# A change to a kernel

A Trainium2 kernel in raw Bass. Each change is traced through the code before it is run; then its result is given, and at the end why.

## The inputs

From the reference program:

~~~python
kernel_name = 'mk_seq_postln_d1_jaxref_r8_ddb7d6'
~~~

The reference program's inputs, by name, type and shape:

~~~text
L0_attn_x: float32 [2, 1024, 128]
L0_attn_norm_m_w: float32 [128]
L0_attn_in_proj_w: float32 [512, 128]
L0_attn_conv_w: float32 [256, 1, 4]
L0_attn_conv_b: float32 [256]
L0_attn_x_proj_w: float32 [33, 256]
L0_attn_dt_w: float32 [256, 1]
L0_attn_dt_b: float32 [256]
L0_attn_A_log: float32 [256, 16]
L0_attn_D_skip: float32 [256]
L0_attn_out_proj_w: float32 [128, 256]
L0_attn_norm_attn_w: float32 [128]
L0_attn_q_w: float32 [128, 128]
L0_attn_k_w: float32 [64, 128]
L0_attn_v_w: float32 [64, 128]
L0_attn_o_w: float32 [128, 128]
L0_attn_norm_ffn_w: float32 [128]
L0_attn_gate_w: float32 [341, 128]
L0_attn_up_w: float32 [341, 128]
L0_attn_down_w: float32 [128, 341]
L0_ffn_w1: float32 [128, 512]
L0_ffn_b1: float32 [512]
L0_ffn_w2: float32 [512, 128]
L0_ffn_b2: float32 [128]
~~~

## The kernel

This version passes the check below.

~~~python
import concourse.bass as bass
from concourse import mybir
from contextlib import ExitStack
BATCH, SEQ, D = 2, 1024, 128
DI, NSTATE, DCONV = 256, 16, 4
HEADS, KV, HD = 4, 2, 32
FFN, MLP = 341, 512
CT = 512
NC = SEQ // CT
NH = DI // 128
NS, DS = 4, 32
NG, DG = NSTATE // NS, DI // DS
QT = SEQ // 128
FM = [128, 128, FFN - 256]
MM = MLP // 128
EPS_RMS, EPS_LN = 1e-6, 1e-5
W_COLS = {"in": 512, "xp": 2 * 33, "out": 256, "q": 128, "k": 64, "v": 64, "o": 128, "gate": FFN,
          "up": FFN, "down": 384, "w1": 512, "w2": 512, "nm": 1, "na": 1, "nf": 1, "cb": 2, "dtw": 2,
          "dtb": 2, "dsk": 2, "b1": 4, "alog": 32}
C_COLS = {"ident": 128, "center": 128, "mean": 128, "selD": 128, "selB": 128, "selC": 128, "sum": 32,
          "mask": 128, "ones": 128}
def offsets(cols):
    at, out = 0, {}
    for name, n in cols.items():
        out[name] = (at, n)
        at += n
    return out, at
W_AT, W_ALL = offsets(W_COLS)
C_AT, C_ALL = offsets(C_COLS)
SIGNALS = {
    "square_ready": 8, "meansq_ready": 8, "log_ready": 8, "rstd_ready": 8, "xn_ready": 2,
    "inproj_ready": 8, "tanh_ready": 8, "gated_ready": 8,
    "xproj_ready": 2, "bc_ready": 2, "dtpre_ready": 4, "abs_ready": 2, "expabs_ready": 2, "log1p_ready": 2,
    "u_ready": 2, "resid_ready": 2, "relulog_ready": 2, "delta_ready": 2, "du_ready": 2,
    "rep_ready": 16, "b_stored": 8, "c_stored": 8,
    "drep_ready": 16, "durep_ready": 16, "decay_ready": 64, "drive_ready": 64, "state_ready": 64,
    "hc_ready": 64, "carry_ready": 32, "hc_summed": 64, "yskip_ready": 4, "y_ready": 4,
    "outproj_ready": 2, "h1_ready": 2, "xn2_ready": 2, "qk_ready": 2, "v_ready": 2, "qk_stored": 2, "v_stored": 2,
    "scores_ready": 32, "max_ready": 32, "probs_ready": 32, "rden_ready": 32, "probsn_ready": 32,
    "pt_ready": 36, "pt_even_stored": 18, "pt_odd_stored": 18, "pv_ready": 36, "attn_stored": 8,
    "oproj_ready": 2, "h2_ready": 2, "xn3_ready": 2,
    "gateup_ready": 6, "gtanh_ready": 6, "gsilu_ready": 6, "swiglu_ready": 6,
    "down_ready": 2, "h3_ready": 2, "sum_ready": 2, "centered_ready": 2, "ln1_ready": 2,
    "mlp_ready": 8, "gelu_ready": 8, "mlpout_ready": 2, "stats_ready": 8, "meanvar_ready": 8,
    "logvar_ready": 1, "rstd2_ready": 1, "out_ready": 1,
}
def build(nc, x, wts, cst, convw, b2, out):
    fp32, bf16 = mybir.dt.float32, mybir.dt.bfloat16
    ALU, ACT, AX = mybir.AluOpType, mybir.ActivationFunctionType, mybir.AxisListType
    LN_EXP = "natural_log_exp_and_others"
    ctx = ExitStack()
    with ctx:
        def sb(name, shape, dt=fp32):
            return ctx.enter_context(nc.sbuf_tensor(name, shape, dt))
        def sem(name):
            return ctx.enter_context(nc.semaphore(name))
        w_sb = sb("w_sb", [128, W_ALL])
        c_sb = sb("c_sb", [128, C_ALL])
        def W(name, a=0, b=None):
            at, n = W_AT[name]
            return w_sb[:, at + a:at + (n if b is None else b)]
        def C(name):
            at, n = C_AT[name]
            return c_sb[:, at:at + n]
        b2_sb = sb("b2_sb", [1, D])
        win_sb = sb("win_sb", [128, 2 * DI])
        wconv_sb = sb("wconv_sb", [128, DCONV, DI])
        wbc_sb = sb("wbc_sb", [128, NH, 4, 32])
        wdt_sb = sb("wdt_sb", [128, NH, 128])
        wout_sb = sb("wout_sb", [128, NH, D])
        wq_sb = sb("wq_sb", [128, D])
        wk_sb = sb("wk_sb", [128, HEADS, HD])
        wv_sb = sb("wv_sb", [128, KV * HD])
        wgate_sb = sb("wgate_sb", [128, FFN])
        wup_sb = sb("wup_sb", [128, FFN])
        wdown_sb = sb("wdown_sb", [128, 3, D])
        a_sb = sb("a_sb", [128, DG * NG])
        cbh_sb = sb("cbh_sb", [128, NH])
        dskh_sb = sb("dskh_sb", [128, NH])
        identb = sb("identb", [128, 128], bf16)
        maskb = sb("maskb", [128, 128], bf16)
        eps_sb = sb("eps_sb", [128, 2])
        x_sb = sb("x_sb", [128, SEQ])
        sq_sb = sb("sq_sb", [128, NC, CT])
        log_sb = sb("log_sb", [128, NC, CT])
        rstd_sb = sb("rstd_sb", [128, NC, CT])
        xn_sb = sb("xn_sb", [128, DCONV - 1 + SEQ])
        xs_sb = sb("xs_sb", [128, NC, NH, CT])
        zs_sb = sb("zs_sb", [128, NC, NH, CT])
        bc_sb = sb("bc_sb", [128, NC, CT])
        dt_sb = sb("dt_sb", [128, NC, NH, CT])
        e_sb = sb("e_sb", [128, NC, NH, CT])
        l_sb = sb("l_sb", [128, NC, NH, CT])
        delta_sb = sb("delta_sb", [128, NC, NH, CT])
        du_sb = sb("du_sb", [128, NC, NH, CT])
        brep_sb = sb("brep_sb", [128, NC, NG, CT])
        crep_sb = sb("crep_sb", [128, NC, NG, CT])
        NDEC, NDRV, NST, NHC = 6, 4, 4, 4
        decay_sb = sb("decay_sb", [128, NDEC, CT])
        drive_sb = sb("drive_sb", [128, NDRV, CT])
        state_sb = sb("state_sb", [128, NST, CT])
        hc_sb = sb("hc_sb", [128, NHC, CT])
        carry_sb = sb("carry_sb", [128, DG * NG])
        y_sb = dt_sb
        convw_sb = decay_sb[:, 0:2, :].rearrange("p a t -> p (a t)").rearrange("p (j d) -> p j d", j=DCONV)
        v_sb, th_sb = drive_sb, state_sb
        u_sb, r_sb = hc_sb[:, 0:2, :], hc_sb[:, 2:4, :]
        pt_sb = decay_sb[:, 0:2, :]
        out_sb = decay_sb[:, 2:4, :].rearrange("p a t -> p (a t)").rearrange("p (t d) -> p t d", t=QT)
        h1_sb = zs_sb[:, 0, :, :].rearrange("p a t -> p (a t)")
        xn2_sb = e_sb[:, 0, :, :].rearrange("p a t -> p (a t)")
        q_sb = e_sb[:, 1, :, :].rearrange("p a t -> p (a t)")
        k_sb = l_sb[:, 0, :, :].rearrange("p a t -> p (a t)")
        vt_sb = sb("vt_sb", [128, QT, KV * HD])
        probs_sb = [brep_sb[:, :, :, :].rearrange("p c g t -> p (c g t)"),
                    crep_sb[:, :, :, :].rearrange("p c g t -> p (c g t)")]
        negmax_sb = sb("negmax_sb", [128, QT * HEADS])
        den_sb = sb("den_sb", [128, QT * HEADS])
        rden_sb = sb("rden_sb", [128, QT * HEADS])
        attn_sb = l_sb[:, 1, :, :].rearrange("p a t -> p (a t)")
        h2_sb = du_sb[:, 0, :, :].rearrange("p a t -> p (a t)")
        swi_sb = brep_sb[:, :, 0:3, :]
        s_sb = delta_sb[:, 0, :, :]
        ln1_sb = delta_sb[:, 1, :, :]
        gelu_sb = crep_sb
        stats_sb = sb("stats_sb", [128, QT, 6])
        mv_sb = sb("mv_sb", [128, QT, 2])
        lv_sb = sb("lv_sb", [128, QT])
        spare_sb = sb("spare_sb", [128, 1])
        rs2_sb = sb("rs2_sb", [128, QT])
        ps = ctx.enter_context(nc.psum_tensor("ps", [128, 8 * CT], fp32))
        def bank(k, a=0, b=CT, rows=slice(0, 128)):
            return ps[rows, k * CT + a:k * CT + b]
        loaded = sem("loaded")
        x_loaded = sem("x_loaded")
        out_stored = sem("out_stored")
        setup_dve = sem("setup_dve")
        setup_act = sem("setup_act")
        setup_pool = sem("setup_pool")
        S = {name: sem(name) for name in SIGNALS}
        def turns(b):
            def wait(eng, name, k):
                eng.wait_ge(S[name], b * SIGNALS[name] + k)
            return wait
        block = ctx.enter_context(nc.Block())
        N_SETUP_DVE = 17
        @block.sync
        def _(sp):
            sp.dma_start(c_sb[:, :], cst).then_inc(loaded, 16)
            sp.dma_start(w_sb[:, :], wts).then_inc(loaded, 16)
            sp.dma_start(convw_sb[:, :, :].rearrange("p j d -> p (j d)"),
                         convw.to_broadcast([128, DCONV * DI])).then_inc(loaded, 16)
            sp.dma_start(b2_sb[:, :], b2).then_inc(loaded, 16)
            with sp.Fori(0, BATCH) as b:
                wait = turns(b)
                wait(sp, "sum_ready", 0)
                sp.dma_start(x_sb[:, :], x[:, bass.ds(b * SEQ, SEQ)]).then_inc(x_loaded, 16)
                wait(sp, "out_ready", 1)
                sp.dma_start(out[:, bass.ds(b * QT, QT), :], out_sb[:, :, :]).then_inc(out_stored, 16)
            sp.wait_ge(out_stored, 16 * BATCH)
        @block.gpsimd
        def _(pool):
            nc.gpsimd.memset(xn_sb[:, 0:DCONV - 1], 0.0)
            nc.gpsimd.memset(eps_sb[:, 0:1], EPS_RMS)
            nc.gpsimd.memset(eps_sb[:, 1:2], EPS_LN).then_inc(setup_pool, 1)
            with pool.Fori(0, BATCH) as b:
                wait = turns(b)
                for c in range(NC):
                    wait(pool, "delta_ready", c + 1)
                    nc.gpsimd.tensor_tensor(du_sb[:, c, :, :], delta_sb[:, c, :, :], xs_sb[:, c, :, :],
                                            ALU.mult).then_inc(S["du_ready"], 1)
                for i in range(64):
                    c, ng = i // 32, (i // 2) % 4
                    wait(pool, "state_ready", i + 1)
                    if ng == 0 and i % 32 == 0:
                        wait(pool, "c_stored", 4 * c + 4)
                    if i >= NHC:
                        wait(pool, "hc_summed", i - NHC + 1)
                    nc.gpsimd.tensor_tensor(hc_sb[:, i % NHC, :], state_sb[:, i % NST, :], crep_sb[:, c, ng, :],
                                            ALU.mult).then_inc(S["hc_ready"], 1)
        @block.scalar
        def _(act):
            act.wait_ge(loaded, 64)
            act.preload_act_table_set(LN_EXP)
            nc.scalar.activation(a_sb[:, :], W("alog"), ACT.Exp).then_inc(setup_act, 1)
            act.wait_ge(setup_pool, 1)
            def squares(src, k):
                nc.scalar.activation(sq_sb[:, k % 2, :], src, ACT.Square).then_inc(S["square_ready"], 1)
            def rstd(wait, k, eps):
                wait(act, "meansq_ready", k + 1)
                nc.scalar.activation(log_sb[:, k % 2, :], bank(6 + k % 2), ACT.Ln,
                                     bias=eps_sb[:, eps:eps + 1]).then_inc(S["log_ready"], 1)
                wait(act, "log_ready", k + 1)
                nc.scalar.activation(rstd_sb[:, k % 2, :], log_sb[:, k % 2, :], ACT.Exp,
                                     scale=-0.5).then_inc(S["rstd_ready"], 1)
            with act.Fori(0, BATCH) as b:
                wait = turns(b)
                act.preload_act_table_set(LN_EXP)
                act.wait_ge(x_loaded, 16 * b + 16)
                for c in range(NC):
                    squares(x_sb[:, c * CT:(c + 1) * CT], c)
                for c in range(NC):
                    rstd(wait, c, 0)
                act.preload_act_table_set("exp_and_others")
                act.wait_ge(setup_dve, N_SETUP_DVE)
                for u in range(8):
                    half = u % 2
                    wait(act, "inproj_ready", u + 1)
                    if u >= 4:
                        wait(act, "gated_ready", u - 3)
                    if u % 4 < 2:
                        nc.scalar.activation(v_sb[:, u % 4, :], bank(u % 4), ACT.Identity,
                                             bias=W("cb", half, half + 1))
                        nc.scalar.activation(th_sb[:, u % 4, :], bank(u % 4), ACT.Tanh, scale=0.5,
                                             bias=cbh_sb[:, half:half + 1]).then_inc(S["tanh_ready"], 1)
                    else:
                        nc.scalar.activation(th_sb[:, u % 4, :], bank(u % 4), ACT.Tanh,
                                             scale=0.5).then_inc(S["tanh_ready"], 1)
                act.preload_act_table_set(LN_EXP)
                for c in range(NC):
                    wait(act, "xproj_ready", c + 1)
                    nc.scalar.activation(bc_sb[:, c, :], bank(6), ACT.Copy).then_inc(S["bc_ready"], 1)
                    wait(act, "dtpre_ready", 2 * c + 2)
                    nc.scalar.activation(l_sb[:, c, :, :], dt_sb[:, c, :, :], ACT.Abs).then_inc(S["abs_ready"], 1)
                    for g in range(NG):
                        wait(act, "rep_ready", 8 * c + g + 1)
                        nc.scalar.activation(brep_sb[:, c, g, :], bank(g), ACT.Copy).then_inc(S["b_stored"], 1)
                    wait(act, "abs_ready", c + 1)
                    nc.scalar.activation(e_sb[:, c, :, :], l_sb[:, c, :, :], ACT.Exp,
                                         scale=-1.0).then_inc(S["expabs_ready"], 1)
                    wait(act, "expabs_ready", c + 1)
                    nc.scalar.activation(l_sb[:, c, :, :], e_sb[:, c, :, :], ACT.Ln,
                                         bias=C("ones")[:, 0:1]).then_inc(S["log1p_ready"], 1)
                for i in range(64):
                    s, pr = i % 2, (i // 8) % 4
                    ng = (i // 2) % 4
                    if ng == 0:
                        wait(act, "drep_ready", 2 * (i // 8) + s + 1)
                    if i >= NDEC:
                        wait(act, "state_ready", i - NDEC + 1)
                    col = (2 * pr + s) * NG + ng
                    nc.scalar.activation(decay_sb[:, i % NDEC, :], bank(s), ACT.Exp,
                                         scale=a_sb[:, col:col + 1]).then_inc(S["decay_ready"], 1)
                for c in range(NC):
                    wait(act, "h1_ready", c + 1)
                    squares(h1_sb[:, c * CT:(c + 1) * CT], 2 + c)
                    rstd(wait, 2 + c, 0)
                for c in range(NC):
                    wait(act, "qk_ready", c + 1)
                    nc.scalar.activation(q_sb[:, c * CT:(c + 1) * CT], bank(2 * c), ACT.Copy)
                    nc.scalar.activation(k_sb[:, c * CT:(c + 1) * CT], bank(2 * c + 1),
                                         ACT.Copy).then_inc(S["qk_stored"], 1)
                def transposed(t):
                    wait(act, "pt_ready", t + 1)
                    if t >= 2:
                        wait(act, "pv_ready", t - 1)
                    nc.scalar.activation(pt_sb[:, t % 2, :], bank(4 + t % 2),
                                         ACT.Copy).then_inc(S["pt_even_stored"], 1)
                for i in range(QT + 1):
                    for h in range(HEADS):
                        if i < QT:
                            n = i * HEADS + h
                            K = (i + 1) * 128
                            wait(act, "max_ready", n + 1)
                            nc.scalar.activation(probs_sb[i % 2][:, h * SEQ:h * SEQ + K],
                                                 ps[:, (h % 2) * 2 * CT:(h % 2) * 2 * CT + K], ACT.Exp,
                                                 bias=negmax_sb[:, n:n + 1],
                                                 accum_out=den_sb[:, n:n + 1]).then_inc(S["probs_ready"], 1)
                        for t in tiles_of(i - 1, h):
                            if t % 2 == 0:
                                transposed(t)
                    if i >= 1:
                        wait(act, "pv_ready", first_tile(i))
                        nc.scalar.activation(attn_sb[:, (i - 1) * 128:i * 128],
                                             bank(6 + (i - 1) % 2, 0, 128),
                                             ACT.Copy).then_inc(S["attn_stored"], 1)
                for c in range(NC):
                    wait(act, "h2_ready", c + 1)
                    squares(h2_sb[:, c * CT:(c + 1) * CT], 4 + c)
                    rstd(wait, 4 + c, 0)
                act.preload_act_table_set("exp_and_others")
                for u in range(6):
                    rows = slice(0, FM[u % 3])
                    wait(act, "gateup_ready", u + 1)
                    if u >= 4:
                        wait(act, "gsilu_ready", u - 3)
                    nc.scalar.activation(th_sb[rows, u % 4, :], bank(2 * (u % 2), rows=rows), ACT.Tanh,
                                         scale=0.5).then_inc(S["gtanh_ready"], 1)
                act.preload_act_table_set(LN_EXP)
                for c in range(NC):
                    wait(act, "centered_ready", c + 1)
                    squares(bank(4 + c), 6 + c)
                for c in range(NC):
                    rstd(wait, 6 + c, 1)
                for u in range(8):
                    m = u % MM
                    wait(act, "mlp_ready", u + 1)
                    nc.scalar.activation(gelu_sb[:, u // MM, m, :], bank(u % 4), ACT.Gelu,
                                         bias=W("b1", m, m + 1)).then_inc(S["gelu_ready"], 1)
                act.preload_act_table_set(LN_EXP)
                wait(act, "meanvar_ready", 8)
                nc.scalar.activation(lv_sb[:, :], mv_sb[:, :, 1], ACT.Ln,
                                     bias=eps_sb[:, 1:2]).then_inc(S["logvar_ready"], 1)
                wait(act, "logvar_ready", 1)
                nc.scalar.activation(rs2_sb[:, :], lv_sb[:, :], ACT.Exp,
                                     scale=-0.5).then_inc(S["rstd2_ready"], 1)
        @block.vector
        def _(dve):
            dve.wait_ge(loaded, 64)
            n_setup = [0]
            def done(ins):
                n_setup[0] += 1
                ins.then_inc(setup_dve, 1)
            done(nc.vector.tensor_scalar(win_sb[:, :], W("in"), W("nm"), None, ALU.mult))
            done(nc.vector.tensor_scalar(wbc_sb[:, :, :, :],
                                         W("xp").rearrange("p (h n) -> p h n", h=NH)[:, :, 0:32]
                                         .rearrange("p h (a n) -> p h a n", a=1).to_broadcast([128, NH, 4, 32]),
                                         0.5, None, ALU.mult))
            for h in range(NH):
                done(nc.vector.tensor_scalar(wdt_sb[:, h, :], W("xp", 33 * h + 32, 33 * h + 33)
                                             .to_broadcast([128, 128]), 0.5, None, ALU.mult))
            done(nc.vector.tensor_scalar(wout_sb[:, :, :].rearrange("p h n -> p (h n)"), W("out"), 0.5, None,
                                         ALU.mult))
            done(nc.vector.tensor_scalar(wq_sb[:, :], W("q"), W("na"), float(HD) ** -0.5, ALU.mult, ALU.mult))
            done(nc.vector.tensor_scalar(wk_sb[:, :, :].rearrange("p (k r) d -> p k r d", k=KV),
                                         W("k").rearrange("p (k a d) -> p k a d", k=KV, a=1)
                                         .to_broadcast([128, KV, HEADS // KV, HD]),
                                         W("na"), None, ALU.mult))
            done(nc.vector.tensor_scalar(wv_sb[:, :], W("v"), W("na"), None, ALU.mult))
            done(nc.vector.tensor_scalar(wgate_sb[:, :], W("gate"), W("nf"), None, ALU.mult))
            done(nc.vector.tensor_scalar(wup_sb[:, :], W("up"), W("nf"), None, ALU.mult))
            done(nc.vector.tensor_scalar(wdown_sb[:, :, :].rearrange("p h n -> p (h n)"), W("down"), 0.5, None,
                                         ALU.mult))
            done(nc.vector.tensor_scalar(cbh_sb[:, :], W("cb"), 0.5, None, ALU.mult))
            done(nc.vector.tensor_scalar(dskh_sb[:, :], W("dsk"), 0.5, None, ALU.mult))
            done(nc.vector.tensor_copy(identb[:, :], C("ident")))
            done(nc.vector.tensor_copy(maskb[:, :], C("mask")))
            dve.wait_ge(setup_act, 1)
            done(nc.vector.tensor_scalar(a_sb[:, :], a_sb[:, :], -1.0, None, ALU.mult))
            dve.wait_ge(setup_dve, n_setup[0])
            for j in range(DCONV):
                last = nc.vector.tensor_tensor(wconv_sb[:, j, :], win_sb[:, 0:DI], convw_sb[:, j, :], ALU.mult)
            done(last)
            assert n_setup[0] == N_SETUP_DVE
            dve.wait_ge(setup_pool, 1)
            with dve.Fori(0, BATCH) as b:
                wait = turns(b)
                dve.wait_ge(x_loaded, 16 * b + 16)
                for c in range(NC):
                    wait(dve, "rstd_ready", c + 1)
                    nc.vector.tensor_tensor(xn_sb[:, DCONV - 1 + c * CT:DCONV - 1 + (c + 1) * CT],
                                            x_sb[:, c * CT:(c + 1) * CT], rstd_sb[:, c, :],
                                            ALU.mult).then_inc(S["xn_ready"], 1)
                for u in range(8):
                    c, half = u // 4, u % 2
                    wait(dve, "tanh_ready", u + 1)
                    src = v_sb[:, u % 4, :] if u % 4 < 2 else bank(u % 4)
                    dst = xs_sb if u % 4 < 2 else zs_sb
                    nc.vector.scalar_tensor_tensor(out=dst[:, c, half, :], in0=th_sb[:, u % 4, :], scalar=1.0, in1=src,
                                                   op0=ALU.add, op1=ALU.mult).then_inc(S["gated_ready"], 1)
                for c in range(NC):
                    wait(dve, "xproj_ready", c + 1)
                    for h in range(NH):
                        nc.vector.tensor_scalar(dt_sb[:, c, h, :], bank(7), W("dtw", h, h + 1), W("dtb", h, h + 1),
                                                ALU.mult, ALU.add).then_inc(S["dtpre_ready"], 1)
                    for g in range(NG):
                        wait(dve, "rep_ready", 8 * c + 4 + g + 1)
                        nc.vector.tensor_copy(crep_sb[:, c, g, :], bank(g)).then_inc(S["c_stored"], 1)
                    wait(dve, "expabs_ready", c + 1)
                    nc.vector.tensor_scalar(u_sb[:, :, :], e_sb[:, c, :, :], 1.0, None,
                                            ALU.add).then_inc(S["u_ready"], 1)
                    wait(dve, "u_ready", c + 1)
                    nc.vector.scalar_tensor_tensor(out=r_sb[:, :, :], in0=u_sb[:, :, :], scalar=-1.0,
                                                   in1=e_sb[:, c, :, :], op0=ALU.add,
                                                   op1=ALU.subtract).then_inc(S["resid_ready"], 1)
                    wait(dve, "log1p_ready", c + 1)
                    nc.vector.scalar_tensor_tensor(out=delta_sb[:, c, :, :], in0=dt_sb[:, c, :, :], scalar=0.0,
                                                   in1=l_sb[:, c, :, :], op0=ALU.max,
                                                   op1=ALU.add).then_inc(S["relulog_ready"], 1)
                    wait(dve, "relulog_ready", c + 1)
                    nc.vector.tensor_tensor(delta_sb[:, c, :, :], delta_sb[:, c, :, :], r_sb[:, :, :],
                                            ALU.subtract).then_inc(S["delta_ready"], 1)
                def drive(i):
                    c, s, ng = i // 32, i % 2, (i // 2) % 4
                    if ng == 0:
                        wait(dve, "durep_ready", 2 * (i // 8) + s + 1)
                    if i % 32 == 0:
                        wait(dve, "b_stored", 4 * c + 4)
                    if i >= NDRV:
                        wait(dve, "state_ready", i - NDRV + 1)
                    nc.vector.tensor_tensor(drive_sb[:, i % NDRV, :], bank(2 + s), brep_sb[:, c, ng, :],
                                            ALU.mult).then_inc(S["drive_ready"], 1)
                def finish_y(k):
                    c, h = k // NH, k % NH
                    wait(dve, "hc_summed", 16 * (k + 1))
                    nc.vector.scalar_tensor_tensor(out=y_sb[:, c, h, :], in0=xs_sb[:, c, h, :],
                                                   scalar=dskh_sb[:, h:h + 1], in1=bank(4 + h), op0=ALU.mult,
                                                   op1=ALU.add).then_inc(S["yskip_ready"], 1)
                    wait(dve, "yskip_ready", k + 1)
                    nc.vector.tensor_tensor(y_sb[:, c, h, :], y_sb[:, c, h, :], zs_sb[:, c, h, :],
                                            ALU.mult).then_inc(S["y_ready"], 1)
                drive(0)
                drive(1)
                for i in range(64):
                    c, tile = i // 32, i % 32
                    if i + 2 < 64:
                        drive(i + 2)
                    wait(dve, "decay_ready", i + 1)
                    wait(dve, "drive_ready", i + 1)
                    if i >= NST:
                        wait(dve, "hc_ready", i - NST + 1)
                    if c:
                        wait(dve, "carry_ready", tile + 1)
                    nc.vector.tensor_tensor_scan(state_sb[:, i % NST, :], decay_sb[:, i % NDEC, :],
                                                 drive_sb[:, i % NDRV, :], carry_sb[:, tile:tile + 1] if c else 0.0,
                                                 ALU.mult, ALU.add).then_inc(S["state_ready"], 1)
                    if c == 0:
                        wait(dve, "state_ready", i + 1)
                        nc.vector.tensor_copy(carry_sb[:, tile:tile + 1],
                                              state_sb[:, i % NST, CT - 1:CT]).then_inc(S["carry_ready"], 1)
                    if i % 16 == 5 and i > 16:
                        finish_y(i // 16 - 1)
                finish_y(3)
                for c in range(NC):
                    wait(dve, "outproj_ready", c + 1)
                    nc.vector.tensor_tensor(h1_sb[:, c * CT:(c + 1) * CT], x_sb[:, c * CT:(c + 1) * CT], bank(c),
                                            ALU.add).then_inc(S["h1_ready"], 1)
                for c in range(NC):
                    wait(dve, "rstd_ready", 2 + c + 1)
                    nc.vector.tensor_tensor(xn2_sb[:, c * CT:(c + 1) * CT], h1_sb[:, c * CT:(c + 1) * CT],
                                            rstd_sb[:, c, :], ALU.mult).then_inc(S["xn2_ready"], 1)
                for c in range(NC):
                    wait(dve, "v_ready", c + 1)
                    nc.vector.tensor_copy(vt_sb[:, 4 * c:4 * c + 4, :].rearrange("p a n -> p (a n)"),
                                          bank(4 + c, 0, 256)).then_inc(S["v_stored"], 1)
                def transposed(t):
                    wait(dve, "pt_ready", t + 1)
                    if t >= 2:
                        wait(dve, "pv_ready", t - 1)
                    nc.vector.tensor_copy(pt_sb[:, t % 2, :], bank(4 + t % 2)).then_inc(S["pt_odd_stored"], 1)
                for i in range(QT + 1):
                    for h in range(HEADS + 1):
                        if i < QT and h < HEADS:
                            n = i * HEADS + h
                            K = (i + 1) * 128
                            wait(dve, "scores_ready", n + 1)
                            nc.vector.tensor_reduce(negmax_sb[:, n:n + 1],
                                                    ps[:, (h % 2) * 2 * CT:(h % 2) * 2 * CT + K], AX.X, ALU.max,
                                                    negate=True).then_inc(S["max_ready"], 1)
                        if h < HEADS:
                            for t in tiles_of(i - 1, h):
                                if t % 2:
                                    transposed(t)
                        if i < QT and h >= 1:
                            n = i * HEADS + h - 1
                            K = (i + 1) * 128
                            wait(dve, "probs_ready", n + 1)
                            nc.vector.reciprocal(rden_sb[:, n:n + 1], den_sb[:, n:n + 1]).then_inc(S["rden_ready"], 1)
                            wait(dve, "rden_ready", n + 1)
                            p = probs_sb[i % 2][:, (h - 1) * SEQ:(h - 1) * SEQ + K]
                            nc.vector.tensor_scalar(p, p, rden_sb[:, n:n + 1], None,
                                                    ALU.mult).then_inc(S["probsn_ready"], 1)
                for c in range(NC):
                    wait(dve, "oproj_ready", c + 1)
                    nc.vector.tensor_tensor(h2_sb[:, c * CT:(c + 1) * CT], h1_sb[:, c * CT:(c + 1) * CT], bank(c),
                                            ALU.add).then_inc(S["h2_ready"], 1)
                for c in range(NC):
                    wait(dve, "rstd_ready", 4 + c + 1)
                    nc.vector.tensor_tensor(xn2_sb[:, c * CT:(c + 1) * CT], h2_sb[:, c * CT:(c + 1) * CT],
                                            rstd_sb[:, c, :], ALU.mult).then_inc(S["xn3_ready"], 1)
                for u in range(6):
                    c, m = u // 3, u % 3
                    rows = slice(0, FM[m])
                    wait(dve, "gtanh_ready", u + 1)
                    nc.vector.scalar_tensor_tensor(out=v_sb[rows, u % 4, :], in0=th_sb[rows, u % 4, :], scalar=1.0,
                                                   in1=bank(2 * (u % 2), rows=rows), op0=ALU.add,
                                                   op1=ALU.mult).then_inc(S["gsilu_ready"], 1)
                    wait(dve, "gsilu_ready", u + 1)
                    nc.vector.tensor_tensor(swi_sb[rows, c, m, :], v_sb[rows, u % 4, :],
                                            bank(2 * (u % 2) + 1, rows=rows), ALU.mult).then_inc(S["swiglu_ready"], 1)
                for c in range(NC):
                    wait(dve, "down_ready", c + 1)
                    nc.vector.tensor_tensor(s_sb[:, c, :], h2_sb[:, c * CT:(c + 1) * CT], bank(6 + c),
                                            ALU.add).then_inc(S["h3_ready"], 1)
                    wait(dve, "h3_ready", c + 1)
                    nc.vector.tensor_tensor(s_sb[:, c, :], s_sb[:, c, :], x_sb[:, c * CT:(c + 1) * CT],
                                            ALU.add).then_inc(S["sum_ready"], 1)
                for c in range(NC):
                    wait(dve, "rstd_ready", 6 + c + 1)
                    nc.vector.tensor_tensor(ln1_sb[:, c, :], rstd_sb[:, c, :], bank(4 + c),
                                            ALU.mult).then_inc(S["ln1_ready"], 1)
                for t in range(QT):
                    wait(dve, "mlpout_ready", t // 4 + 1)
                    nc.vector.bn_stats(stats_sb[:, t, :], bank(6 + t // 4, (t % 4) * 128, (t % 4) * 128 + 128)
                                       ).then_inc(S["stats_ready"], 1)
                wait(dve, "stats_ready", QT)
                nc.vector.memset(spare_sb[:, :], 0.0)
                for t in range(QT):
                    nc.vector.bn_aggr(mv_sb[:, t, :], stats_sb[:, t, :]).then_inc(S["meanvar_ready"], 1)
                wait(dve, "rstd2_ready", 1)
                wait(dve, "meanvar_ready", 8)
                dve.wait_ge(out_stored, 16 * b)
                for t in range(QT):
                    last = nc.vector.tensor_scalar(out_sb[:, t, :],
                                                   bank(6 + t // 4, (t % 4) * 128, (t % 4) * 128 + 128),
                                                   mv_sb[:, t, 0:1], rs2_sb[:, t:t + 1], ALU.subtract, ALU.mult)
                last.then_inc(S["out_ready"], 1)
        @block.tensor
        def _(pe):
            mm = nc.tensor.matmul
            def meansq(wait, k):
                wait(pe, "square_ready", k + 1)
                mm(bank(6 + k % 2), C("mean"), sq_sb[:, k % 2, :], start=True,
                   stop=True).then_inc(S["meansq_ready"], 1)
            pe.wait_ge(loaded, 64)
            pe.wait_ge(setup_dve, N_SETUP_DVE)
            with pe.Fori(0, BATCH) as b:
                wait = turns(b)
                for c in range(NC):
                    meansq(wait, c)
                for u in range(8):
                    c, half = u // 4, u % 2
                    wait(pe, "xn_ready", c + 1)
                    if u >= 4:
                        wait(pe, "gated_ready", u - 3)
                    if u % 4 < 2:
                        for j in range(DCONV):
                            last = mm(bank(u % 4), wconv_sb[:, j, half * 128:(half + 1) * 128],
                                      xn_sb[:, c * CT + j:c * CT + j + CT], start=(j == 0), stop=(j == DCONV - 1))
                    else:
                        last = mm(bank(u % 4), win_sb[:, DI + half * 128:DI + (half + 1) * 128],
                                  xn_sb[:, DCONV - 1 + c * CT:DCONV - 1 + (c + 1) * CT], start=True, stop=True)
                    last.then_inc(S["inproj_ready"], 1)
                for c in range(NC):
                    wait(pe, "gated_ready", 4 * c + 2)
                    if c:
                        wait(pe, "bc_ready", c)
                        wait(pe, "dtpre_ready", 2 * c)
                    for h in range(NH):
                        mm(bank(6), wbc_sb[:, h, :, :].rearrange("p a n -> p (a n)"), xs_sb[:, c, h, :],
                           start=(h == 0), stop=(h == NH - 1))
                    for h in range(NH):
                        last = mm(bank(7), wdt_sb[:, h, :], xs_sb[:, c, h, :], start=(h == 0), stop=(h == NH - 1))
                    last.then_inc(S["xproj_ready"], 1)
                    wait(pe, "bc_ready", c + 1)
                    for g in range(NG):
                        if c:
                            wait(pe, "c_stored", 4 * (c - 1) + g + 1)
                        else:
                            wait(pe, "gated_ready", 5 + g)
                        mm(bank(g), C("selB")[32 * g:32 * g + 32, :], bc_sb[32 * g:32 * g + 32, c, :], start=True,
                           stop=True).then_inc(S["rep_ready"], 1)
                    for g in range(NG):
                        wait(pe, "b_stored", 4 * c + g + 1)
                        mm(bank(g), C("selC")[32 * g:32 * g + 32, :], bc_sb[32 * g:32 * g + 32, c, :], start=True,
                           stop=True).then_inc(S["rep_ready"], 1)
                def spread(p):
                    c = p // 4
                    for s in range(2):
                        dg = 2 * (p % 4) + s
                        h, j = dg // 4, dg % 4
                        rows = slice(32 * j, 32 * j + 32)
                        if p == 0:
                            wait(pe, "c_stored", 8)
                            wait(pe, "du_ready", 1)
                        else:
                            wait(pe, "drive_ready", 8 * p - 1 + s)
                        if p == 4 and s == 0:
                            wait(pe, "du_ready", 2)
                        mm(bank(2 + s), C("selD")[rows, :], du_sb[rows, c, h, :], start=True,
                           stop=True).then_inc(S["durep_ready"], 1)
                        if p:
                            wait(pe, "decay_ready", 8 * p - 1 + s)
                        mm(bank(s), C("selD")[rows, :], delta_sb[rows, c, h, :], start=True,
                           stop=True).then_inc(S["drep_ready"], 1)
                spread(0)
                for i in range(64):
                    c, pr, ng, s = i // 32, (i // 8) % 4, (i // 2) % 4, i % 2
                    dg = 2 * pr + s
                    h, j = dg // 4, dg % 4
                    if i % 8 == 4 and i + 8 < 64 + 4:
                        spread(i // 8 + 1)
                    if c and pr % 2 == 0 and ng == 0:
                        wait(pe, "yskip_ready", NH * (c - 1) + h + 1)
                    wait(pe, "hc_ready", i + 1)
                    mm(bank(4 + h, rows=slice(32 * j, 32 * j + 32)), C("sum"), hc_sb[:, i % NHC, :],
                       start=(ng == 0), stop=(ng == NG - 1)).then_inc(S["hc_summed"], 1)
                for c in range(NC):
                    for h in range(NH):
                        wait(pe, "y_ready", NH * c + h + 1)
                        last = mm(bank(c), wout_sb[:, h, :], y_sb[:, c, h, :], start=(h == 0), stop=(h == NH - 1))
                    last.then_inc(S["outproj_ready"], 1)
                for c in range(NC):
                    meansq(wait, 2 + c)
                for c in range(NC):
                    wait(pe, "xn2_ready", c + 1)
                    xn2 = xn2_sb[:, c * CT:(c + 1) * CT]
                    wait(pe, "h1_ready", 2)
                    mm(bank(2 * c), wq_sb[:, :], xn2, start=True, stop=True)
                    mm(bank(2 * c + 1), wk_sb[:, :, :].rearrange("p a n -> p (a n)"), xn2, start=True,
                       stop=True).then_inc(S["qk_ready"], 1)
                    for t in range(4):
                        last = mm(bank(4 + c, 64 * t, 64 * t + 64), xn2[:, t * 128:(t + 1) * 128], wv_sb[:, :],
                                  start=True, stop=True)
                    last.then_inc(S["v_ready"], 1)
                def scores(i, h):
                    n = i * HEADS + h
                    rows = slice(32 * h, 32 * h + 32)
                    wait(pe, "qk_stored", NC)
                    if n >= 2:
                        wait(pe, "probs_ready", n - 1)
                    for k0 in range(0, (i + 1) * 128, CT):
                        k1 = min(k0 + CT, (i + 1) * 128)
                        diag = k1 == (i + 1) * 128
                        last = mm(bank(2 * (h % 2) + k0 // CT, 0, k1 - k0), q_sb[rows, i * 128:(i + 1) * 128],
                                  k_sb[rows, k0:k1], start=True, stop=not diag)
                    last = mm(bank(2 * (h % 2) + k0 // CT, k1 - k0 - 128, k1 - k0), identb[:, :], maskb[:, :],
                              start=False, stop=True)
                    last.then_inc(S["scores_ready"], 1)
                STORED = ("pt_even_stored", "pt_odd_stored")
                def transpose(t):
                    i, j = tile_at(t)
                    wait(pe, "probsn_ready", (i + 1) * HEADS)
                    if t >= 2:
                        wait(pe, STORED[t % 2], t // 2)
                    elif t == 0:
                        wait(pe, "v_stored", 1)
                    else:
                        wait(pe, "v_stored", 2)
                    for h in range(HEADS):
                        last = nc.tensor.transpose(bank(4 + t % 2, h * 128, (h + 1) * 128),
                                                   probs_sb[i % 2][:, h * SEQ + j * 128:h * SEQ + (j + 1) * 128],
                                                   C("ident"))
                    last.then_inc(S["pt_ready"], 1)
                def weighted(t):
                    i, j = tile_at(t)
                    wait(pe, STORED[t % 2], t // 2 + 1)
                    if j == 0 and i >= 2:
                        wait(pe, "attn_stored", i - 1)
                    for h in range(HEADS):
                        kv = h // (HEADS // KV)
                        last = mm(bank(6 + i % 2, 0, 128, rows=slice(32 * h, 32 * h + 32)),
                                  vt_sb[:, j, kv * HD:(kv + 1) * HD], pt_sb[:, t % 2, h * 128:(h + 1) * 128],
                                  start=(j == 0), stop=(j == i))
                    last.then_inc(S["pv_ready"], 1)
                for i in range(QT + 1):
                    for h in range(HEADS):
                        if i < QT:
                            scores(i, h)
                        for t in tiles_of(i - 1, h):
                            transpose(t)
                            if t > first_tile(i - 1):
                                weighted(t - 1)
                    if i >= 1:
                        weighted(first_tile(i) - 1)
                for c in range(NC):
                    wait(pe, "attn_stored", 4 * c + 4)
                    wait(pe, "probs_ready", 32)
                    mm(bank(c), W("o"), attn_sb[:, c * CT:(c + 1) * CT], start=True,
                       stop=True).then_inc(S["oproj_ready"], 1)
                for c in range(NC):
                    meansq(wait, 4 + c)
                for u in range(6):
                    c, m = u // 3, u % 3
                    rows = slice(0, FM[m])
                    wait(pe, "xn3_ready", c + 1)
                    wait(pe, "h2_ready", 2)
                    if u >= 2:
                        wait(pe, "swiglu_ready", u - 1)
                    xn3 = xn2_sb[:, c * CT:(c + 1) * CT]
                    mm(bank(2 * (u % 2), rows=rows), wgate_sb[:, m * 128:m * 128 + FM[m]], xn3, start=True, stop=True)
                    mm(bank(2 * (u % 2) + 1, rows=rows), wup_sb[:, m * 128:m * 128 + FM[m]], xn3, start=True,
                       stop=True).then_inc(S["gateup_ready"], 1)
                for c in range(NC):
                    for m in range(3):
                        wait(pe, "swiglu_ready", 3 * c + m + 1)
                        last = mm(bank(6 + c), wdown_sb[0:FM[m], m, :], swi_sb[0:FM[m], c, m, :], start=(m == 0),
                                  stop=(m == 2))
                    last.then_inc(S["down_ready"], 1)
                for c in range(NC):
                    wait(pe, "sum_ready", c + 1)
                    mm(bank(4 + c), C("center"), s_sb[:, c, :], start=True,
                       stop=True).then_inc(S["centered_ready"], 1)
                for c in range(NC):
                    meansq(wait, 6 + c)
                for u in range(8):
                    c, m = u // MM, u % MM
                    wait(pe, "ln1_ready", c + 1)
                    if u >= 4:
                        wait(pe, "gelu_ready", u - 3)
                    mm(bank(u % 4), W("w1", m * 128, (m + 1) * 128), ln1_sb[:, c, :], start=True,
                       stop=True).then_inc(S["mlp_ready"], 1)
                for c in range(NC):
                    wait(pe, "gelu_ready", MM * (c + 1))
                    for t in range(4):
                        o = bank(6 + c, t * 128, (t + 1) * 128)
                        mm(o, ln1_sb[:, c, t * 128:(t + 1) * 128], C("ident"), start=True, stop=False)
                        mm(o, C("ones")[0:1, :], b2_sb[:, :], start=False, stop=False)
                        for m in range(MM):
                            last = mm(o, gelu_sb[:, c, m, t * 128:(t + 1) * 128], W("w2", m * 128, (m + 1) * 128),
                                      start=False, stop=(m == MM - 1))
                    last.then_inc(S["mlpout_ready"], 1)
def first_tile(i):
    return i * (i + 1) // 2
def tile_at(t):
    i = 0
    while first_tile(i + 1) <= t:
        i += 1
    return i, t - first_tile(i)
def tiles_of(i, quarter):
    if i < 0:
        return range(0)
    n = i + 1
    a, b = n * quarter // 4, n * (quarter + 1) // 4
    return range(first_tile(i) + a, first_tile(i) + b)
def kernel(**inputs):
    import numpy as np
    import concourse.bacc as bacc
    from concourse.bass_utils import run_bass_kernel_spmd
    f = {k.replace("L0_", ""): np.asarray(v) for k, v in inputs.items()}
    def halves(a, n):
        return a.reshape(n, 128, -1).transpose(1, 0, 2).reshape(128, -1)
    down = np.zeros((384, D), np.float32)
    down[:FFN] = f["attn_down_w"].T
    alog = f["attn_A_log"].reshape(DG, DS, NG, NS).transpose(3, 1, 0, 2).reshape(128, DG * NG)
    parts = {
        "in": f["attn_in_proj_w"].T, "xp": halves(f["attn_x_proj_w"].T, 2), "out": halves(f["attn_out_proj_w"].T, 2),
        "q": f["attn_q_w"].T, "k": f["attn_k_w"].T, "v": f["attn_v_w"].T, "o": f["attn_o_w"].T,
        "gate": f["attn_gate_w"].T, "up": f["attn_up_w"].T, "down": halves(down, 3),
        "w1": f["ffn_w1"], "w2": halves(f["ffn_w2"], 4),
        "nm": f["attn_norm_m_w"][:, None], "na": f["attn_norm_attn_w"][:, None], "nf": f["attn_norm_ffn_w"][:, None],
        "cb": f["attn_conv_b"].reshape(2, 128).T, "dtw": f["attn_dt_w"].reshape(2, 128).T,
        "dtb": f["attn_dt_b"].reshape(2, 128).T, "dsk": f["attn_D_skip"].reshape(2, 128).T,
        "b1": f["ffn_b1"].reshape(4, 128).T, "alog": alog,
    }
    wts = np.ascontiguousarray(np.concatenate([parts[k] for k in W_COLS], axis=1))
    p, q = np.arange(128)[:, None], np.arange(128)[None, :]
    eye = (p == q).astype(np.float32)
    consts = {
        "ident": eye, "center": eye - np.float32(1 / 128), "mean": np.full((128, 128), 1 / 128, np.float32),
        "selD": (p % 32 == q % 32).astype(np.float32),
        "selB": (p % 32 == 4 * (p // 32) + q // 32) * np.float32(0.5),
        "selC": (p % 32 == 16 + 4 * (p // 32) + q // 32).astype(np.float32),
        "sum": (p % 32 == np.arange(32)[None, :]).astype(np.float32),
        "mask": np.where(q > p, np.float32(-1e30), np.float32(0)),
        "ones": np.ones((128, 128), np.float32),
    }
    cst = np.ascontiguousarray(np.concatenate([consts[k] for k in C_COLS], axis=1).astype(np.float32))
    arrays = {
        "x": np.ascontiguousarray(f["attn_x"].reshape(BATCH * SEQ, D).T), "wts": wts, "cst": cst,
        "convw": np.ascontiguousarray(f["attn_conv_w"][:, 0, :].T.reshape(1, -1)), "b2": f["ffn_b2"].reshape(1, D),
    }
    nc = bacc.Bacc("TRN2", target_bir_lowering=False, num_devices=1)
    args = [nc.dram_tensor(n, a.shape, mybir.dt.float32, kind="ExternalInput").ap() for n, a in arrays.items()]
    out = nc.dram_tensor("out", (128, BATCH * QT, D), mybir.dt.float32, kind="ExternalOutput").ap()
    build(nc, *args, out)
    r = run_bass_kernel_spmd(nc, [arrays], core_ids=[0])
    return np.ascontiguousarray(r.results[0]["out"].transpose(1, 0, 2)).reshape(BATCH, SEQ, D)
~~~

## The check

Each version is built for the chip and then run in the instruction-level simulator with its race detector on. The run must end, and the outputs must be finite and agree with the reference within bounds. A version can fail by a data race, a semaphore race, a deadlock, NaN or inf, wrong values, a read of memory that it has not written, or a refusal by the build. The simulator fills memory that was never written with NaN and refuses most reads of bytes that still belong to an earlier tile.

## Change 1, to the kernel above

~~~diff
--- before.py
+++ after.py
@@ -131,9 +131,10 @@
         ps = ctx.enter_context(nc.psum_tensor("ps", [128, 8 * CT], fp32))
         def bank(k, a=0, b=CT, rows=slice(0, 128)):
             return ps[rows, k * CT + a:k * CT + b]
+        MEANSQ = [4, 5, 6, 7, 6, 7, 6, 7]
         loaded = sem("loaded")
         x_loaded = sem("x_loaded")
-        out_stored = sem("out_stored")
+        out_free = sem("out_free")
         setup_dve = sem("setup_dve")
         setup_act = sem("setup_act")
         setup_pool = sem("setup_pool")
@@ -150,14 +151,15 @@
             sp.dma_start(w_sb[:, :], wts).then_inc(loaded, 16)
             sp.dma_start(convw_sb[:, :, :].rearrange("p j d -> p (j d)"),
                          convw.to_broadcast([128, DCONV * DI])).then_inc(loaded, 16)
-            sp.dma_start(b2_sb[:, :], b2).then_inc(loaded, 16)
-            with sp.Fori(0, BATCH) as b:
-                wait = turns(b)
-                wait(sp, "sum_ready", 0)
-                sp.dma_start(x_sb[:, :], x[:, bass.ds(b * SEQ, SEQ)]).then_inc(x_loaded, 16)
-                wait(sp, "out_ready", 1)
-                sp.dma_start(out[:, bass.ds(b * QT, QT), :], out_sb[:, :, :]).then_inc(out_stored, 16)
-            sp.wait_ge(out_stored, 16 * BATCH)
+            sp.dma_start(b2_sb[:, :], b2).then_inc(out_free, 16)
+            sp.dma_start(x_sb[:, :], x[:, 0:SEQ]).then_inc(x_loaded, 16)
+            for b in range(BATCH):
+                if b + 1 < BATCH:
+                    sp.wait_ge(S["sum_ready"], NC * (b + 1))
+                    sp.dma_start(x_sb[:, :], x[:, (b + 1) * SEQ:(b + 2) * SEQ]).then_inc(x_loaded, 16)
+                sp.wait_ge(S["out_ready"], b + 1)
+                sp.dma_start(out[:, b * QT:(b + 1) * QT, :], out_sb[:, :, :]).then_inc(out_free, 16)
+            sp.wait_ge(out_free, 16 + 16 * BATCH)
         @block.gpsimd
         def _(pool):
             nc.gpsimd.memset(xn_sb[:, 0:DCONV - 1], 0.0)
@@ -180,7 +182,7 @@
                                             ALU.mult).then_inc(S["hc_ready"], 1)
         @block.scalar
         def _(act):
-            act.wait_ge(loaded, 64)
+            act.wait_ge(loaded, 48)
             act.preload_act_table_set(LN_EXP)
             nc.scalar.activation(a_sb[:, :], W("alog"), ACT.Exp).then_inc(setup_act, 1)
             act.wait_ge(setup_pool, 1)
@@ -188,7 +190,7 @@
                 nc.scalar.activation(sq_sb[:, k % 2, :], src, ACT.Square).then_inc(S["square_ready"], 1)
             def rstd(wait, k, eps):
                 wait(act, "meansq_ready", k + 1)
-                nc.scalar.activation(log_sb[:, k % 2, :], bank(6 + k % 2), ACT.Ln,
+                nc.scalar.activation(log_sb[:, k % 2, :], bank(MEANSQ[k]), ACT.Ln,
                                      bias=eps_sb[:, eps:eps + 1]).then_inc(S["log_ready"], 1)
                 wait(act, "log_ready", k + 1)
                 nc.scalar.activation(rstd_sb[:, k % 2, :], log_sb[:, k % 2, :], ACT.Exp,
@@ -231,6 +233,7 @@
                     wait(act, "expabs_ready", c + 1)
                     nc.scalar.activation(l_sb[:, c, :, :], e_sb[:, c, :, :], ACT.Ln,
                                          bias=C("ones")[:, 0:1]).then_inc(S["log1p_ready"], 1)
+                act.wait_ge(out_free, 16 * b + 16)
                 for i in range(64):
                     s, pr = i % 2, (i // 8) % 4
                     ng = (i // 2) % 4
@@ -306,7 +309,7 @@
                                      scale=-0.5).then_inc(S["rstd2_ready"], 1)
         @block.vector
         def _(dve):
-            dve.wait_ge(loaded, 64)
+            dve.wait_ge(loaded, 48)
             n_setup = [0]
             def done(ins):
                 n_setup[0] += 1
@@ -499,7 +502,7 @@
                     nc.vector.bn_aggr(mv_sb[:, t, :], stats_sb[:, t, :]).then_inc(S["meanvar_ready"], 1)
                 wait(dve, "rstd2_ready", 1)
                 wait(dve, "meanvar_ready", 8)
-                dve.wait_ge(out_stored, 16 * b)
+                dve.wait_ge(out_free, 16 * b + 16)
                 for t in range(QT):
                     last = nc.vector.tensor_scalar(out_sb[:, t, :],
                                                    bank(6 + t // 4, (t % 4) * 128, (t % 4) * 128 + 128),
@@ -510,9 +513,10 @@
             mm = nc.tensor.matmul
             def meansq(wait, k):
                 wait(pe, "square_ready", k + 1)
-                mm(bank(6 + k % 2), C("mean"), sq_sb[:, k % 2, :], start=True,
+                mm(bank(MEANSQ[k]), C("mean"), sq_sb[:, k % 2, :], start=True,
                    stop=True).then_inc(S["meansq_ready"], 1)
-            pe.wait_ge(loaded, 64)
+            pe.wait_ge(loaded, 48)
+            pe.wait_ge(out_free, 16)
             pe.wait_ge(setup_dve, N_SETUP_DVE)
             with pe.Fori(0, BATCH) as b:
                 wait = turns(b)
~~~

### Trace

1. The hunks, in order.
- `MEANSQ = [4, 5, 6, 7, 6, 7, 6, 7]` is new; semaphore `out_stored` becomes `out_free`.
- SP: the `b2_sb` load now increments `out_free`. The x load of batch 0 comes before the loop. The loop is now Python: x load of batch 1 after `sum_ready`, then the store after `out_ready`. The final wait is `16 + 16 * BATCH`.
- ACT: `loaded` 48 instead of 64; `rstd` reads `bank(MEANSQ[k])`; a new `act.wait_ge(out_free, 16 * b + 16)` stands before the decay loop.
- DVE: `loaded` 48; the wait before the `out_sb` writes is `out_free` 16*b + 16.
- PE: `meansq` writes `bank(MEANSQ[k])`; `loaded` 48, plus `out_free` 16.

2. Setup loads. `loaded` now gets c_sb, w_sb and convw: 3 x 16 = 48. The Trainium skill (DMA page) says only the full total proves that the data of DMAs sharing a semaphore landed. 48 is the full total, so ACT, DVE and PE see all three. Who reads `b2_sb`? Only the PE's `mm(o, C("ones")[0:1, :], b2_sb[:, :], ...)`, and PE waits for `out_free` 16 first. Closed by `pe.wait_ge(out_free, 16)`.

3. Can an `out_free` wait be met by the wrong DMA? Values by hand: b2 brings 0 to 16, store 0 brings 16 to 32, store 1 brings 32 to 48. Store 0 is issued after `out_ready` 1. That increment needs DVE's last op, which needs `mlpout_ready`, which needs PE, which passed `out_free` 16. So b2 has landed before store 0 is issued, and the two never overlap in flight. Store 1 is issued after `out_ready` 2, and DVE in batch 1 waits for 32 before its output writes, so store 0 is over. ACT at b = 0 waits for 16 and at b = 1 for 32; its b = 0 wait precedes `rstd2_ready`, hence store 0. SP ends at 16 + 32 = 48. Each threshold has one set of increments.

4. The x load of batch 1. SP trip b = 0: wait `sum_ready` 2, load x[:, 1024:2048], wait `out_ready` 1, store 0. Trip b = 1: no load, wait `out_ready` 2, store 1. `sum_ready` counts 2 per batch, and 2 is the c = 1 increment. Readers of `x_sb` in batch 0: ACT `squares`, DVE xn multiply, DVE h1 add, DVE sum add. The sum adds are the last. The ACT squares were seen by PE through `square_ready`, then by ACT's rstd, then by DVE through `rstd_ready`. After `sum_ready` 2 the MLP part reads `ln1_sb`, `gelu_sb`, weights and PSUM, never `x_sb`, and no tile aliases `x_sb`. `x_loaded` goes 16, 32; the first load had completed since ACT and DVE waited for 16. No fault.

5. What may now run ahead? Earlier the x load of batch 1 followed `out_ready` 1, so all of batch 1 followed DVE's output ops. Now ACT, once past `rstd2_ready`, can start batch 1 while DVE still reads banks 6 and 7 in the eight `tensor_scalar` ops and writes `out_sb`. ACT's run ahead: squares k = 0, 1 into `sq_sb`; PE meansq 0, 1; ACT Ln and Exp into `log_sb`, `rstd_sb`. Then PE inproj waits for `xn_ready` 2*1 + 1, issued by DVE after its output ops, so the lead stops there. ACT's tanh waits for inproj, and Pool waits for `delta_ready`.

6. PE meansq 0 and 1 during DVE's reads of banks 6 and 7. With the old 6 + k % 2 these would meet. With `MEANSQ[0] = 4` and `MEANSQ[1] = 5` they write banks 4 and 5, and DVE reads 6 and 7. Different banks, so no collision by the PSUM page of the Trainium skill.

7. Are banks 4 and 5 free at batch 1's start? Last accesses in batch 0: PE's `center` matmul, ACT `squares(bank(4 + c), 6 + c)`, DVE ln1 `rstd_sb[:, c, :], bank(4 + c)`. PE waited for `square_ready` 7 and 8 in meansq 6, 7, and for `ln1_ready` 1 and 2 in the w1 matmuls. Both readers are over before PE reaches batch 1. Closed by `wait(pe, "ln1_ready", c + 1)`.

8. Within a batch, banks 4 and 5 next get the hc sums, `bank(4 + h, ...)`. ACT's Ln of bank 4/5 precedes `rstd_ready`, which DVE needs for xn, which inproj needs. Hence ordered. For k = 2 to 7, MEANSQ gives 6, 7, 6, 7, 6, 7, equal to 6 + k % 2; writer and reader use the same list, so values agree.

9. SBUF written ahead. `sq_sb` slots: last read by meansq 6, 7, finished before ACT's Ln through `meansq_ready`. `log_sb` is ACT's own, with the Exp observed? The Exp of k = 6 read slot 0; `rstd_ready` 7 was awaited by DVE before ln1, and ACT awaited `meanvar_ready` 8 from DVE after ln1. `rstd_sb` was read by DVE ln1, and `ln1_ready` leads through PE's MLP to `mlp_ready`, which ACT awaited for gelu. So both slots are free. `rs2_sb` and `mv_sb`, still read by DVE's output ops, are not touched until the end of batch 1. `eps_sb` is constant.

10. Banks 6 and 7 in batch 1: the first writer is now xproj, `mm(bank(6), ...)`, after `gated_ready` 8 + 2. DVE issues the gating ops after the batch 0 output ops; the VectorE queue is strict FIFO, and the semaphore fires on completion of the later op. The output ops of batch 0 also end in `out_ready`, and `out_free` covers the store. Banks 0 to 3: ACT's gelu reads are seen by `gelu_ready` 8 at PE. Closed.

11. `out_sb` is `decay_sb[:, 2:4, :]`. Store 0 reads it while batch 1 runs. Who writes slots 2 and 3 in batch 1? ACT decay i = 2, 3, 8, 9 and so on. Now `act.wait_ge(out_free, 16 * b + 16)` at b = 1 needs 32, i.e. store 0 complete. `pt_sb` uses slots 0 and 1 and comes later. The batch 1 output writes follow `dve.wait_ge(out_free, 32)`. `convw_sb` (slots 0 and 1) is read in setup, which ACT awaits through `setup_dve`.

12. Is there a cycle? ACT at b = 1 waits for store 0, which needs SP past `sum_ready` 2 and `out_ready` 1. `out_ready` 1 needs DVE with `rstd2_ready` 1, issued by ACT in batch 0, and `out_free` 16. SP's x load waits on nothing from batch 1. At b = 0 all waits on `out_free` need only b2. No cycle.

13. Monotone counters while ACT leads: `square_ready` 9, 10, `rstd_ready` 9, 10 rise while DVE sits at output ops, but DVE has already passed its `rstd_ready` 8 wait, and each counter has a single incrementing engine. Its next waits, 9 and 10, match k = 0, 1 of batch 1.

14. Weighing: no fault was found. The riskiest new access is meansq 0/1 of batch 1 overlapping DVE's last reads; the bank choice 4, 5 and `wait(pe, "ln1_ready", c + 1)` close it. The next is decay over `out_sb`, closed by the new ACT wait. The forecast is a pass.

Verdict before the run: it passes the check (chance of passing: 92 in 100).

### Result

The version passed the check.

## Why change 1 passed

A near version failed with a data race:

~~~text
PsumBankConflict: PSUM bank conflict (core 0): PE WRITE(ps) and the earlier DVE READ(ps) both use PSUM bank 6, partitions 0-31, and nothing orders them: the earlier instruction is DVE instruction #381 and engine PE is only synchronized with DVE instructions through #377.
[cut]
~~~

From that version to this one:

~~~diff
--- before.py
+++ after.py
@@ -132,4 +132,5 @@
         def bank(k, a=0, b=CT, rows=slice(0, 128)):
             return ps[rows, k * CT + a:k * CT + b]
+        MEANSQ = [4, 5, 6, 7, 6, 7, 6, 7]
         loaded = sem("loaded")
         x_loaded = sem("x_loaded")
@@ -190,5 +191,5 @@
             def rstd(wait, k, eps):
                 wait(act, "meansq_ready", k + 1)
-                nc.scalar.activation(log_sb[:, k % 2, :], bank(6 + k % 2), ACT.Ln,
+                nc.scalar.activation(log_sb[:, k % 2, :], bank(MEANSQ[k]), ACT.Ln,
                                      bias=eps_sb[:, eps:eps + 1]).then_inc(S["log_ready"], 1)
                 wait(act, "log_ready", k + 1)
@@ -513,5 +514,5 @@
             def meansq(wait, k):
                 wait(pe, "square_ready", k + 1)
-                mm(bank(6 + k % 2), C("mean"), sq_sb[:, k % 2, :], start=True,
+                mm(bank(MEANSQ[k]), C("mean"), sq_sb[:, k % 2, :], start=True,
                    stop=True).then_inc(S["meansq_ready"], 1)
             pe.wait_ge(loaded, 48)
~~~

The change lets batch 1 begin early. SP now loads the next x after `sum_ready`. In the old kernel, that load stood behind `wait(sp, "out_ready", 1)`, so ACT's squares, and PE's `meansq` after them, followed DVE's last output op.

Now ACT leaves batch 0 after `rstd2_ready`, and PE can issue `meansq` 0 and 1 of batch 1 while DVE's eight final `tensor_scalar` ops still read banks 6 and 7. The only edge PE has there comes through ACT, whose Ln waits for `meanvar_ready` 8, before those eight ops.

The near version kept `bank(6 + k % 2)`. Its message says that PE's write and DVE #381's read share bank 6, with PE synchronized only through #377. Likely #377 is the last `bn_aggr` and #381 the `t = 3` output op.

`MEANSQ = [4, 5, ...]`, used by writer and reader alike, moves the two early writes to banks 4 and 5, whose last DVE reads in batch 0 PE has already waited for at `wait(pe, "ln1_ready", c + 1)`. PE's first batch 1 write to bank 6 waits for `gated_ready` 10, after the output ops. The deciding rule, from message and PSUM page: two engines' accesses to one bank and quadrant must be ordered.

The trace in hindsight. The forecast was right. Steps 5 to 7 decided it: step 6 named the very collision that the near version met, "With the old 6 + k % 2 these would meet", and step 7 closed banks 4 and 5 through `ln1_ready`. The counts hold on recounting: `loaded` 48, `out_free` 16, 32, 48, decay slots 2 and 3 at i = 2, 3, 8, 9, and 17 setup increments. The passing run settles, for the checker, the doubts over `out_sb` under the decay writes (step 11), the shared `out_free` (step 3) and the absence of a cycle (step 12). It does not settle them for the chip. No step rested on left-out lines.

To carry over. When a load is moved earlier so that the next loop trip can start before the last one ends, list the first PSUM banks that trip writes and check that each one's last reader is ordered before that write, not merely before the old position of the load.
